# A change to a kernel

A Trainium2 kernel in raw Bass. Each change is traced through the code before it is run; then its result is given, and at the end why.

## The inputs

From the reference program:

~~~python
kernel_name = 'mk_perceiver_d1_seqx_r2_46bd22'
~~~

The reference program's inputs, by name, type and shape:

~~~text
x: float32 [16, 64, 2048]
ctx_4096: float32 [16, 1601, 2048]
L0_xattn_conv_w: float32 [1, 2, 7]
L0_xattn_bn_gamma: float32 [1]
L0_xattn_bn_beta: float32 [1]
L0_attn_wq: float32 [2048, 2048]
L0_attn_wk: float32 [2048, 512]
L0_attn_wv: float32 [2048, 512]
L0_attn_wo: float32 [2048, 2048]
L0_ffn_gate_w: float32 [8, 2048]
L0_ffn_base_w: float32 [2048, 2048]
L0_ffn_base_b: float32 [2048]
L0_ffn_lora_A: float32 [8, 16, 2048]
L0_ffn_lora_B: float32 [8, 2048, 16]
~~~

## The kernel

This version passes the check below. Parts that the changes do not touch are left out, as marked.

~~~python
import numpy as np
import concourse.bass as bass
import concourse.mybir as mybir
F32 = mybir.dt.float32
F32R = mybir.dt.float32r
BF16 = mybir.dt.bfloat16
ALU = mybir.AluOpType
ACT = mybir.ActivationFunctionType
AX = mybir.AxisListType
B, C, L, CM = 16, 64, 2048, 1601
K = 38
NT = 16
# ... lines 13 to 20 stand in the diff
    for p in range(128):
        if p >= 1:
            c[p - 1, C_SHL + p] = 1.0
        if p <= 126:
# ... lines 25 to 32 stand in the diff
    c[:, C_COS:C_COS + 64] = np.cos(ang)[:, d // 2].T
    c[:, C_SIN:C_SIN + 64] = np.where(d % 2 == 0, -1.0, 1.0)[:, None] * np.sin(ang)[:, d // 2].T
    e = np.arange(8)
    c[:, C_TRI:C_TRI + 64] = (e[None, :] < e[:, None]).astype(np.float32).reshape(1, 64)
# ... lines 37 to 42 stand in the diff
        self.q = {n: [] for n in ("vector", "scalar", "gpsimd", "tensor", "sync")}
        self.sem = {n: nc.alloc_semaphore("s_" + n) for n in ("vector", "scalar", "gpsimd", "tensor")}
        self.count = {n: 0 for n in self.sem}
        self.dcount = {}
    def op(self, eng, fn, waits):
        self.count[eng] += 1
        self.q[eng].append((waits, fn, self.sem[eng], 1))
        return (self.sem[eng], self.count[eng])
    def V(self, fn, *w):
        return self.op("vector", fn, w)
    def A(self, fn, *w):
        return self.op("scalar", fn, w)
    def P(self, fn, *w):
        return self.op("gpsimd", fn, w)
    def T(self, fn, *w):
        return self.op("tensor", fn, w)
    def D(self, eng, sem, out, in_, *w):
# ... lines 60 to 65 stand in the diff
            for t in waits:
# ... lines 67 to 75 stand in the diff
    x2d = nc.dram_tensor("x2d", [128, 2, NT, HT], F32).ap()
    base = (nc.sbuf_base + 63) // 64 * 64
    names = [0]
    def at(off, shape, dt=F32):
        names[0] += 1
        return nc.alloc_sbuf_tensor_at(f"t{names[0]}", [128] + shape, dt, offset=base + off)
    KB = 1024
    top = [128 * KB]
    def sb(shape, dt=F32):
        n = 1
        for s in shape:
            n *= s
        n *= 2 if dt == BF16 else 4
        off = top[0]
        top[0] += (n + 31) // 32 * 32
        return at(off, shape, dt)
    def sem(n):
        return nc.alloc_semaphore(n)
    XN = at(0, [2, NT, HT])
    ATH = at(0, [NT, HT], F32R)
    ATL = at(32 * KB, [NT, HT], F32R)
    AF0 = at(0, [NT, HT])
    AF1 = at(32 * KB, [NT, HT])
    XF0 = at(64 * KB, [NT, HT])
    XF1 = at(96 * KB, [NT, HT])
# ... lines 101 to 120 stand in the diff
    SB = [sb([HT]) for _ in range(2)]
    PTs = [sb([HT]) for _ in range(2)]
    qr_off = top[0]
    qr = [sb([HT]) for _ in range(2)]
# ... lines 125 to 166 stand in the diff
    d_ln = sem("d_ln")
    ones = cst[:, C_ONES:C_ONES + 128]
    ident = cst[:, C_ID:C_ID + 128]
    k_c = Q.D("sync", d_c, cst[:, :], cst_d)
    k_c = Q.D("sync", d_c, w16[:, 0:14], cw)
# ... lines 172 to 177 stand in the diff
    def bc(ap, n):
        return ap.rearrange("p (a n) -> p a n", a=1).to_broadcast([128, n, HT])
    def layernorm(x, scratch, bank, waits, bank_free):
        k = V(lambda e: e.tensor_reduce(R1[:, :], over_t(x[:, :, :]), AX.X, ALU.add), *waits)
        k = T(lambda e: e.matmul(bank[:, :], ones, R1[:, :], start=True, stop=True), k, bank_free, k_c)
        k = V(lambda e: e.tensor_scalar(Mn[:, :], bank[:, :], 1.0 / L, None, ALU.mult), k)
        a = V(lambda e: e.tensor_tensor(x[:, 0:11, :], x[:, 0:11, :], bc(Mn[:, :], 11), ALU.subtract), k)
        b = P(lambda e: e.tensor_tensor(x[:, 11:16, :], x[:, 11:16, :], bc(Mn[:, :], 5), ALU.subtract), k)
        k1 = A(lambda e: e.activation(scratch[:, 0:11, :], x[:, 0:11, :], ACT.Square), a)
        k2 = A(lambda e: e.activation(scratch[:, 11:16, :], x[:, 11:16, :], ACT.Square), b)
        k = V(lambda e: e.tensor_reduce(R1[:, :], over_t(scratch[:, :, :]), AX.X, ALU.add), k1, k2)
        k = T(lambda e: e.matmul(bank[:, :], ones, R1[:, :], start=True, stop=True), k)
        k = V(lambda e: e.tensor_scalar(Mn[:, :], bank[:, :], 1.0 / L, EPS, ALU.mult, ALU.add), k)
        bf = k
# ... lines 192 to 248 stand in the diff
    kl = T(lambda e: e.matmul(PA[1][:, 0:192].rearrange("p (g t) -> p g t", t=3), cst[:, C_SHL:C_SHL + 128],
                              st[:, :, 13:16], start=True, stop=True), k)
    kr = T(lambda e: e.matmul(PA[2][:, 0:192].rearrange("p (g t) -> p g t", t=3), cst[:, C_SHR:C_SHR + 128],
                              st[:, :, 0:3], start=True, stop=True), k)
    kl = V(lambda e: e.tensor_copy(Yp[:, :, 0:3], PA[1][:, 0:192].rearrange("p (g t) -> p g t", t=3)), kl)
    k = V(lambda e: e.tensor_copy(Yp[:, :, 19:22], PA[2][:, 0:192].rearrange("p (g t) -> p g t", t=3)), kr)
    Zf = Z[:, :, :].rearrange("p s (b t) -> p (s b) t", t=NT)
    for ch in range(2):
        for tap in range(7):
            src = Yp[:, ch * 32:ch * 32 + 32, tap:tap + 16]
# ... lines 259 to 263 left out
    def total(src, col):
        k1 = V(lambda e: e.tensor_reduce(sc[:, col + 2:col + 4], src, AX.X, ALU.add), k)
        k2 = T(lambda e: e.matmul(PA[1][:, 0:2], ones, sc[:, col + 2:col + 4], start=True, stop=True), k1)
# ... lines 267 to 274 left out
    k = V(lambda e: e.reciprocal(sc[:, 12:14], sc[:, 10:12]), k)
    for s in range(2):
        k = V(lambda e, s=s: e.tensor_scalar(Z[:, s, :], Z[:, s, :], sc[:, 12 + s:13 + s], w16[:, 14:15],
                                             ALU.mult, ALU.mult), k)
    k = V(lambda e: e.tensor_scalar(Z[:, :, :], Z[:, :, :], w16[:, 15:16], 0.0, ALU.add, ALU.max), k)
    k = A(lambda e: e.activation(Zt[:, :, :], Z[:, :, :], ACT.Exp, scale=-1.0), k)
    k = V(lambda e: e.tensor_scalar(Zt[:, :, :], Zt[:, :, :], 1.0, None, ALU.add), k)
    k = V(lambda e: e.reciprocal(A12[:, :, :], Zt[:, :, :]), k)
    k = V(lambda e: e.tensor_tensor(Dm, A12[:, 0, :].rearrange("p (b t) -> p b t", t=NT),
# ... lines 284 to 319 stand in the diff
        k = P(lambda e: e.tensor_tensor(ll, rr, hh.bitcast(F32), ALU.subtract), k, wst["wf"][s])
        wst["raw"][r] = k
        return s, k
    pend = []
    def order(items):
        for it in items:
            pend.append(it)
# ... lines 327 to 333 left out
    def project(X, xk, extra=None):
        i = pan[0] % 3
        pan[0] += 1
        bank = PA[i]
# ... lines 338 to 343 left out
            def fn(e, c=c, s=s, nk=nk):
                for q in range(nk):
                    kt = 4 * c + q
                    xh, xl = (XHx[:, kt, :], XLx[:, kt, :]) if c < 4 else (extra[0][:, :], extra[1][:, :])
                    e.matmul(bank[:, :], wh[s][:, q, :], xl, start=(c == 0 and q == 0), stop=False)
                    e.matmul(bank[:, :], wlo[s][:, q, :], xh, start=False, stop=False)
                    m = e.matmul(bank[:, :], wh[s][:, q, :], xh, start=False, stop=(c == total_ - 1 and q == nk - 1))
                return m
# ... lines 352 to 354 left out
    def wblock(w, nb, extra=False):
        src = w[nb]
        out_ = [(src[:, 4 * c:4 * c + 4, :], 4) for c in range(4)]
# ... lines 358 to 360 left out
    def lnsplit(x, scratch, hi, lo_, waits):
        i = pan[0] % 3
        pan[0] += 1
        k, bf_ = layernorm(x, scratch, PA[i], waits, pa_free[i])
        pa_free[i] = bf_
        a = V(lambda e: e.tensor_tensor(x[:, 0:11, :], x[:, 0:11, :], bc(Rs[:, :], 11), ALU.mult), k)
        b_ = P(lambda e: e.tensor_tensor(x[:, 11:16, :], x[:, 11:16, :], bc(Rs[:, :], 5), ALU.mult), k)
        a1 = A(lambda e: e.activation(hi[:, 0:8, :], x[:, 0:8, :], ACT.Copy), a)
# ... lines 369 to 375 stand in the diff
        sinb = cst[:, C_SIN:C_SIN + 64].rearrange("p (a n) -> p a n", a=1).to_broadcast([128, 8, 64])
        def v3(ap):
            return ap.rearrange("p (a n) -> p a n", n=64)
        a = V(lambda e: e.stream_shuffle(qs[:, :], bank[:, :], swap), k, rope_free[0])
        b_ = V(lambda e: e.tensor_tensor(v3(t1[:, :]), v3(bank[:, :]), cosb, ALU.mult), k, rope_free[0])
        c = P(lambda e: e.tensor_tensor(v3(qs[:, :]), v3(qs[:, :]), sinb, ALU.mult), a)
        d = P(lambda e: e.tensor_tensor(dst, t1[:, :], qs[:, :], ALU.add), b_, c, dst_free)
        rope_free[0] = d
        return d, b_
# ... lines 385 to 441 stand in the diff
        return b_
    def qkv_attention(X, xk, region_free, at_free):
        for nb in range(4):
            order(wblock(wqkv, 16 + nb))
        for nb in range(4):
            order(wblock(wqkv, 20 + nb))
        for nb in range(16):
            order(wblock(wqkv, nb))
# ... lines 450 to 457 left out
        def vturn(j, kx):
            def fn(e):
                for tb in range(4):
                    m = e.transpose(PT[j % 2][:, tb * 128:tb * 128 + 128], SB[j % 2][:, tb * 128:tb * 128 + 128], ident)
                return m
# ... lines 463 to 470 left out
            kx = V(lambda e, j=j, bank=bank: e.tensor_copy(SB[j % 2][:, :], bank[:, :]), k, st_["SB"][j % 2], region_free)
# ... lines 472 to 476 left out
        last = None
        for i in range(18):
            if i >= 2:
                pt = transpose_p(i - 2, sco.pop(i - 2))
            if i < 16:
# ... lines 482 to 486 left out
                kq, bf_ = rope(qr[i % 2][:, :], bank, k, st_["qr"][i % 2] or region_free)
                pa_free[pi] = bf_
                kqs = kq if i == 0 else kq
            if i >= 2:
                last = times_v(i - 2, pt, kvs[-1], at_free)
            if i >= 1 and i <= 16:
                sco[i - 1] = qk_scores(i - 1, kprev, kks[-1])
# ... lines 494 to 501 stand in the diff
        kst = None
        for nb in range(16):
            s = rcn[0] % 2
            rcn[0] += 1
            kr_ = Q.D("sync", d_rc[s], rc[s][:, :], x1d[:, h, nb, :], rc_free[s], k_sx1)
            i, bank, k = project(X, [xk])
            k = V(lambda e, s=s, bank=bank: e.tensor_tensor(ev[s][:, :], bank[:, :], rc[s][:, :], ALU.add), k, kr_, ev_free[s])
# ... lines 509 to 519 left out
        def fn(e):
            for tb in range(4):
                for kt in range(16):
                    xh = XHx[:, kt, tb * 128:tb * 128 + 128]
                    xl = XLx[:, kt, tb * 128:tb * 128 + 128]
                    o_ = b1[:, tb * 8:tb * 8 + 8]
                    e.matmul(o_, xl, gwh[:, kt, :], start=(kt == 0), stop=False)
                    e.matmul(o_, xh, gwl[:, kt, :], start=False, stop=False)
                    m = e.matmul(o_, xh, gwh[:, kt, :], start=False, stop=(kt == 15))
            return m
# ... lines 530 to 535 left out
        for tb in range(4):
# ... lines 537 to 567 left out
        i, bank, kp = project(X, [xk])
# ... lines 569 to 572 left out
    def ffn_half(h, X, xk, need, x2k):
# ... lines 574 to 576 left out
        for nb in range(16):
            s = rcn[0] % 2
            rcn[0] += 1
            kr_ = Q.D("sync", d_rc[s], rc[s][:, :], x2d[:, h, nb, :], rc_free[s], *x2k)
            i, bank, k = project(X, [xk], (lgh, lgl, kl_))
            k = V(lambda e, s=s, bank=bank, nb=nb: e.scalar_tensor_tensor(
                ev[s][:, :], bank[:, :], bbs[:, nb:nb + 1], rc[s][:, :], ALU.add, ALU.add), k, kr_, ev_free[s])
            pa_free[i] = k
            rc_free[s] = k
# ... lines 586 to 593 stand in the diff
    kat, kxd = qkv_attention(XX, [k], k_x1[1], k_x1[1])
    kl1 = Q.D("sync", d_ln, XF0[:, :, :], x1d[:, 1, :, :], k_sx1, kxd)
    k1 = lnsplit(XF0, XF1[:, :, :], XH_, XL_, [kl1])
    ks2, kwo = wo_half(0, AX2, kat)
    kat2, kxd2 = qkv_attention(XX, [k1], None, kwo)
    kl2 = Q.D("sync", d_ln, XF0[:, :, :], x2d[:, 0, :, :], *ks2, kxd2)
    k2 = lnsplit(XF0, XF1[:, :, :], XH_, XL_, [kl2])
# ... lines 601 to 606 left out
    with nc.Block() as block:
        @block.sync
        def _(e):
# ... lines 610 to 623 left out
def layout(x, ctx_4096, conv_w, gamma, beta, wq, wk, wv, wo, gate_w, base_w, base_b, lora_A, lora_B):
# ... lines 625 to 627 left out
    xt = ac(x.reshape(2, HT, 128, NT).transpose(2, 0, 3, 1))
    ctxT = ac(ctx.transpose(0, 2, 1))
# ... lines 630 to 632 left out
    wqkv = ac(w.reshape(128, NT, 24, 128).transpose(2, 0, 1, 3))
    wo_ = ac(f(wo)[cols, :].reshape(16, 128, 128, NT).transpose(3, 1, 0, 2))
    la = f(lora_A).reshape(128, L).T
    wl = ac(la.reshape(128, NT, 128))
    bw = f(base_w).T.reshape(128, NT, 128, NT).transpose(3, 0, 1, 2)
    lb = f(lora_B).transpose(0, 2, 1).reshape(128, 128, NT).transpose(2, 0, 1)
    wb = ac(np.concatenate([bw, lb[:, :, None, :]], axis=2))
    gw = ac(f(gate_w).T.reshape(128, NT, 8))
# ... lines 641 to 647 stand in the diff
    from concourse.bass_utils import run_bass_kernel_spmd
    arrays = layout(x, ctx_4096, L0_xattn_conv_w, L0_xattn_bn_gamma, L0_xattn_bn_beta, L0_attn_wq, L0_attn_wk,
                    L0_attn_wv, L0_attn_wo, L0_ffn_gate_w, L0_ffn_base_w, L0_ffn_base_b, L0_ffn_lora_A,
# ... lines 651 to 653 left out
    out = nc.dram_tensor("out", [128, 2, NT, HT], F32, kind="ExternalOutput").ap()
    build(nc, *args, out)
# ... lines 656 to 658 left out
~~~

## The check

Each version is built for the chip and then run in the instruction-level simulator with its race detector on. The run must end, and the outputs must be finite and agree with the reference within bounds. A version can fail by a data race, a semaphore race, a deadlock, NaN or inf, wrong values, a read of memory that it has not written, or a refusal by the build. The simulator fills memory that was never written with NaN and refuses most reads of bytes that still belong to an earlier tile. The race detector takes semaphore waits and drains, with what follows from them, as order. Queue order serves between TensorE's matmuls and transposes, except in the row-tile case below; on another engine it does not order a compute instruction's write after an earlier compute instruction's read, whatever the distance. It also counts as data races, when nothing orders them, two engines on one PSUM bank and 32-partition quadrant, reads included; two matmuls from different row tiles of one tiling mode into one bank and quadrant; and two Pool instructions in which different Q7 cores both read or both write the same 16 partitions, the cores being counted from each operand's start partition. A wait on an engine's compute instruction covers its earlier compute instructions. Most reads of SBUF or PSUM bytes last written under another tensor's name are refused, padding included.

## Change 1, to the kernel above

~~~diff
--- before.py
+++ after.py
@@ -13,8 +13,11 @@
 HT = 512
 HB = 8
 EPS = 1e-5
+FMAX = 3.4028234663852886e38
+TINY = 1e-20
+U32 = mybir.dt.uint32
 NEG = -1.0e30
-C_ONES, C_SHL, C_SHR, C_ID, C_MASK, C_COS, C_SIN, C_TRI, C_SEL, C_END = 0, 128, 256, 384, 512, 640, 704, 768, 832, 960
+C_ONES, C_SHL, C_SHR, C_ID, C_MASK, C_COS, C_SIN, C_TRI, C_SEL, C_IOTA, C_END = 0, 128, 256, 384, 512, 576, 640, 704, 768, 896, 960
 def constants():
     c = np.zeros((128, C_END), np.float32)
     c[:, C_ONES:C_ONES + 128] = 1.0
@@ -25,8 +28,8 @@
             c[p + 1, C_SHR + p] = 1.0
         c[p, C_ID + p] = 1.0
     q = np.arange(128)
-    ok = (q[:, None] // 64 == q[None, :] // 64) & (q[None, :] <= q[:, None])
-    c[:, C_MASK:C_MASK + 128] = np.where(ok, 0.0, NEG)
+    c[:, C_MASK:C_MASK + 64] = np.where(np.arange(64)[None, :] <= q[:, None] % 64, 0.0, NEG)
+    c[:, C_IOTA:C_IOTA + 64] = np.arange(64)[None, :]
     freqs = (np.float32(1.0) / np.float32(10000.0) ** (np.arange(0, 64, 2, dtype=np.float32) / np.float32(64))).astype(np.float32)
     ang = np.outer(np.arange(64, dtype=np.float32), freqs).astype(np.float32)
     d = q % 64
@@ -37,6 +40,9 @@
     for k in range(8):
         c[k, C_SEL + 16 * k:C_SEL + 16 * k + 16] = 1.0
     return c
+def row_numbers():
+    p, b, t = np.meshgrid(np.arange(128), np.arange(B), np.arange(NT), indexing="ij")
+    return (b * L + p * NT + t + 1).astype(np.float32).reshape(128, B * NT)
 class Queues:
     def __init__(self, nc):
         self.nc = nc
@@ -60,6 +66,8 @@
         self.dcount[sem] = self.dcount.get(sem, 0) + 16
         self.q[eng].append((w, lambda e: e.dma_start(out, in_), sem, 16))
         return (sem, self.dcount[sem])
+    def last(self, eng):
+        return (self.sem[eng], self.count[eng])
     def emit(self, eng, e):
         seen = {}
         for waits, fn, sem, inc in self.q[eng]:
@@ -67,9 +75,10 @@
                 if t is not None and seen.get(t[0], 0) < t[1]:
                     e.wait_ge(t[0], t[1])
                     seen[t[0]] = t[1]
-            if fn is not None:
-                fn(e).then_inc(sem, inc)
-def build(nc, ctxT, xT, cw, bn, cst_d, wqkv, wo, wl, wb, gw, bb, out):
+            if fn is None:
+                continue
+            fn(e).then_inc(sem, inc)
+def build(nc, ctxT, xT, cw, bn, cst_d, rn, wqkv, wo, wl, wb, gw, bb, out):
     Q = Queues(nc)
     V, A, P, T = Q.V, Q.A, Q.P, Q.T
     x1d = nc.dram_tensor("x1d", [128, 2, NT, HT], F32).ap()
@@ -101,20 +110,39 @@
     XL_ = at(64 * KB, [NT, HT], F32R)
     XH_ = at(96 * KB, [NT, HT], F32R)
     AL_ = ATL
-    NR = 3
-    RS = (2 * CM * 4 + 63) // 64 * 64
-    ring = [at(64 * KB + i * RS, [2, CM]) for i in range(NR)]
+    NR = 8
+    RS = (CM * 4 + 63) // 64 * 64
+    ring = [at(64 * KB + i * RS, [CM]) for i in range(NR)]
     o = 64 * KB + NR * RS
-    o = (o + 63) // 64 * 64
-    crc = at(o, [NT, C]); o += 4096
-    sbc = at(o, [NT, C]); o += 4096
-    tk = at(o, [2, 40]); o += 320
-    cnd = at(o, [2, C]); o += 512
-    gtb = at(o, [C]); o += 256
-    eqb = at(o, [C]); o += 256
-    prb = at(o, [C]); o += 256
-    sm = at(o, [8]); o += 64
-    assert o <= 128 * KB
+    Mb = []
+    for i in range(3):
+        Mb.append(at(o, [CM], BF16))
+        o += 3232
+    scr = at(o, [CM], BF16); o += 3232
+    L4 = at(o, [2, NT, 4])
+    dq = [at(o + 256 * y, [NT, 7], BF16) for y in range(2)]
+    o += 512
+    L2 = at(o, [2, NT, 2]); o += 256
+    nT = at(o, [2, 2]); o += 32
+    assert o <= 128 * KB, o
+    G = ring[0]
+    pend_ = at(64 * KB + RS + 3 * KB + 256, [1])
+    w256 = at(64 * KB + RS, [256])
+    oh = at(64 * KB + RS + KB, [256], U32)
+    c64 = at(64 * KB + RS + 2 * KB, [64])
+    eqb = at(64 * KB + RS + 2 * KB + 256, [64])
+    prb = at(64 * KB + RS + 2 * KB + 512, [64])
+    tk = at(64 * KB + RS + 2 * KB + 768, [40])
+    sm = at(64 * KB + RS + 3 * KB, [16])
+    idx = at(64 * KB + RS + 3 * KB + 64, [1], U32)
+    fl2 = at(64 * KB + RS + 3 * KB + 128, [4])
+    flu = at(64 * KB + RS + 3 * KB + 192, [2], U32)
+    ke = at(64 * KB + 2 * RS, [NT, C], U32)
+    kf2 = at(64 * KB + 3 * RS, [NT, C])
+    crc = [at(64 * KB + i * 4 * KB, [NT, C]) for i in range(2)]
+    sbc = [at(72 * KB + i * 4 * KB, [NT, C]) for i in range(2)]
+    jnk = at(80 * KB, [C])
+    Yp = at(88 * KB, [4 * B, 22])
     mask_off = top[0]
     kT = sb([4, HT])
     Vt = sb([4, HT])
@@ -125,42 +153,49 @@
     qs_off = top[0]
     qs = sb([HT])
     t1 = sb([HT])
-    assert top[0] - mask_off >= 32 * KB
-    mask = at(mask_off, [B, NT, C], BF16)
-    raw = [sb([4, 128]) for _ in range(3)]
+    raw = [sb([4, 128]) for _ in range(4)]
     wh = [sb([4, 128], F32R) for _ in range(4)]
     wlo = [sb([4, 128], F32R) for _ in range(4)]
+    rc = [sb([HT]) for _ in range(2)]
+    ev = [sb([HT]) for _ in range(2)]
+    assert top[0] - mask_off >= 64 * KB
+    cand = at(mask_off, [B, NT, C])
+    lsq = [at(mask_off + 60 * KB + 2 * KB * i, [HT]) for i in range(2)]
+    gwr = at(mask_off + 56 * KB, [NT, 8])
     cst = sb([C_END])
     Mn = sb([HT])
     Rs = sb([HT])
+    r1_off = top[0]
     R1 = sb([HT])
-    tx_off = top[0]
-    rc = [sb([HT]) for _ in range(2)]
-    ev = [sb([HT]) for _ in range(2)]
+    thr = at(r1_off, [B, NT])
+    cut = at(r1_off + KB, [B, NT])
     stat_off = top[0]
     stat = sb([4, B, NT])
+    flg = at(stat_off, [B, NT])
+    rid = at(stat_off + KB, [B, NT])
+    v8 = at(stat_off + 2 * KB, [2, NT, 8])
+    cnt = at(stat_off + 3 * KB, [3, 2, NT])
+    ins = at(stat_off + 3 * KB + 384, [3, 2, NT], U32)
+    identb = at(stat_off + 3 * KB + 768, [128], BF16)
     lgh = at(stat_off, [HT], F32R)
     lgl = at(stat_off + 2 * KB, [HT], F32R)
     t2 = at(qs_off, [HT])
-    gwr = sb([NT, 8])
     gwh = sb([NT, 8], F32R)
     gwl = sb([NT, 8], F32R)
     bbs = sb([NT])
     w16 = sb([16])
     sc = sb([160])
     assert top[0] <= nc.sbuf_usable_end - base, top[0]
-    Yp = at(64 * KB, [4 * B, 22])
-    Z = at(64 * KB + 4 * B * 22 * 4, [2, 256])
-    Zt = at(64 * KB + 4 * B * 22 * 4 + 2048, [2, 256])
-    A12 = at(64 * KB + 4 * B * 22 * 4 + 4096, [2, 256])
+    Z = at(88 * KB + 4 * B * 22 * 4, [2, 256])
+    Zt = at(88 * KB + 4 * B * 22 * 4 + 2048, [2, 256])
+    A12 = at(88 * KB + 4 * B * 22 * 4 + 4096, [2, 256])
     Dm = stat[:, 0, :, :]
     A2 = stat[:, 1, :, :]
-    tx = [at(tx_off + 4096 * i, [NT, C]) for i in range(2)]
     ps = [nc.alloc_psum_tensor(f"ps{i}", [128, 512], F32) for i in range(8)]
     PA, PS_, PT, PO = ps[0:3], ps[3:5], ps[5:7], ps[7]
     d_c = sem("d_c"); d_x = [sem("d_x0"), sem("d_x1")]
     d_r = [sem(f"d_r{i}") for i in range(NR)]
-    d_w = [sem(f"d_w{i}") for i in range(3)]
+    d_w = [sem(f"d_w{i}") for i in range(4)]
     d_xr = [sem("d_xr0"), sem("d_xr1")]
     d_s = sem("d_s"); d_s2 = sem("d_s2"); d_rc = [sem("d_rc0"), sem("d_rc1")]
     d_o = [sem("d_o0"), sem("d_o1")]
@@ -172,6 +207,7 @@
     k_c = Q.D("sync", d_c, w16[:, 14:16], bn)
     k_c = Q.D("sync", d_c, bbs[:, :], bb)
     k_c = Q.D("sync", d_c, gwr[:, :, :], gw)
+    k_c = Q.D("sync", d_c, rid[:, :, :], rn.rearrange("p (b t) -> p b t", t=NT))
     k_x = [Q.D("sync", d_x[h], XN[:, h, :, :], xT[:, h, :, :]) for h in range(2)]
     def over_t(ap):
         return ap.rearrange("p t n -> p n t")
@@ -192,57 +228,277 @@
         k = A(lambda e: e.activation(R1[:, :], Mn[:, :], ACT.Sqrt), k)
         k = V(lambda e: e.reciprocal(Rs[:, :], R1[:, :]), k)
         return k, bf
-    k_xn = []
-    bf = None
-    for h in range(2):
-        x = XN[:, h, :, :]
-        k, bf = layernorm(x, (XF0 if h == 0 else XF1)[:, :, :], PA[0], [k_x[h]] + k_xn, bf)
-        a = V(lambda e, x=x: e.tensor_tensor(x[:, 0:11, :], x[:, 0:11, :], bc(Rs[:, :], 11), ALU.mult), k)
-        b = P(lambda e, x=x: e.tensor_tensor(x[:, 11:16, :], x[:, 11:16, :], bc(Rs[:, :], 5), ALU.mult), k)
-        k_xn += [a, b]
-    freed = [None] * NR
-    free_all = None
-    k_prev = k_xn[-2]
-    k_cs = None
-    k_tile = None
+    kgh = A(lambda e: e.activation(gwh[:, :, :], gwr[:, :, :], ACT.Copy), k_c)
+    k_gw = V(lambda e: e.tensor_tensor(gwl[:, :, :], gwr[:, :, :], gwh[:, :, :].bitcast(F32), ALU.subtract), kgh)
+    k_idb = V(lambda e: e.tensor_copy(identb[:, :], ident), k_c)
+    def ln0():
+        sq = [None, None]
+        b0 = None
+        for h in range(2):
+            x = XN[:, h, :, :]
+            def total_of(e, x=x):
+                for t in range(NT):
+                    m = e.matmul(ps[6][:, :], ones, x[:, t, :], start=(t == 0), stop=(t == NT - 1))
+                return m
+            k = T(total_of, k_x[h], k_c, b0)
+            km = A(lambda e: e.activation(Mn[:, :], ps[6][:, :], ACT.Copy, scale=1.0 / L), k,
+                   Q.last("gpsimd") if h else None)
+            for t in range(NT):
+                xt = x[:, t, :]
+                k1 = P(lambda e, xt=xt: e.tensor_tensor(xt, xt, Mn[:, :], ALU.subtract), km)
+                k2 = P(lambda e, xt=xt, t=t: e.tensor_tensor(lsq[t % 2][:, :], xt, xt, ALU.mult), k1, sq[t % 2])
+                yield
+                sq[t % 2] = T(lambda e, t=t: e.matmul(ps[7][:, :], ones, lsq[t % 2][:, :],
+                                                      start=(t == 0), stop=(t == NT - 1)), k2, b0 if t == 0 else None)
+            k = V(lambda e: e.tensor_scalar(Mn[:, :], ps[7][:, :], 1.0 / L, EPS, ALU.mult, ALU.add), sq[1])
+            b0 = k
+            k = A(lambda e: e.activation(Mn[:, :], Mn[:, :], ACT.Sqrt), k)
+            k = V(lambda e: e.reciprocal(Rs[:, :], Mn[:, :]), k)
+            for t in range(NT):
+                xt = x[:, t, :]
+                P(lambda e, xt=xt: e.tensor_tensor(xt, xt, Rs[:, :], ALU.mult), k)
+                if t % 2:
+                    yield
+        yield
+    NG = B * NT // 2
+    bankf = [None] * 6
+    bankn = [0]
+    mbf = [None] * 3
+    mbn = [0]
+    freed = [[] for _ in range(NR)]
+    kl, kA, kB, kC, kD, kv8 = {}, {}, {}, {}, {}, {}
+    kcp = {}
+    SHRINK = float(np.float32(1.0) - np.float32(2.0 ** -24))
+    k_scr = [None]
+    k_thr = V(lambda e: e.memset(thr[:, :, :], FMAX))
+    k_cut = V(lambda e: e.memset(cut[:, :, :], float(C)))
+    small_free = [[], []]
+    def where(n):
+        return n // NT % 2, n % NT
+    def load(n):
+        s = n % NR
+        b, t = n // NT, n % NT
+        kl[n] = Q.D("sync", d_r[s], ring[s][:, :], ctxT[b].rearrange("(p t) c -> p t c", t=NT)[:, t, :], *freed[s])
+    def cand_copy(n):
+        b, t = n // NT, n % NT
+        kcp[n] = P(lambda e, n=n, b=b, t=t: e.tensor_copy(cand[:, b, t, :], ring[n % NR][:, 0:C]), kl[n],
+                   k_gw if b >= 14 else None, k_ln0[0] if b == 15 else None)
+    def stage_a(g):
+        for n in (2 * g, 2 * g + 1):
+            y, t = where(n)
+            if t == 0:
+                for w in small_free[y]:
+                    pass
+            k = V(lambda e, n=n, y=y, t=t: e.max(v8[:, y, t, :], ring[n % NR][:, 0:C]), kl[n], *small_free[y])
+        y, t = where(2 * g)
+        k = V(lambda e, y=y, t=t, g=g: e.tensor_scalar(nT[:, g % 2, :], v8[:, y, t:t + 2, 3], TINY, -1.0,
+                                                       ALU.max, ALU.mult), k, kA.get(g - 2))
+        for n in (2 * g, 2 * g + 1):
+            y, t = where(n)
+            k_scr[0] = A(lambda e, n=n, y=y, t=t, g=g: e.activation(
+                scr[:, :], ring[n % NR][:, :], ACT.Sign, bias=nT[:, g % 2, n % 2:n % 2 + 1], scale=SHRINK,
+                accum_out=cnt[:, 0, y, t:t + 1]), k, k_scr[0])
+        kA[g] = k_scr[0]
+    def count(n, step, sc_ap, kw):
+        m = mbn[0] % 3
+        mbn[0] += 1
+        q = bankn[0] % 6
+        bankn[0] += 1
+        y, t = where(n)
+        k = V(lambda e, m=m, n=n: e.tensor_scalar(Mb[m][:, :], ring[n % NR][:, :], sc_ap, None, ALU.is_gt), kw, mbf[m])
+        kc = k
+        def fn(e, m=m, q=q):
+            for c in range(13):
+                w = min(128, CM - 128 * c)
+                mm = e.matmul(ps[q][:, 0:w], identb[:, :], Mb[m][:, 128 * c:128 * c + w], start=(c == 0), stop=(c == 12))
+            return mm
+        k = T(fn, k, bankf[q], k_idb)
+        mbf[m] = k
+        return q, k, kc, (y, t, step)
+    def gather_counts(lst):
+        for q, k, _, (y, t, step) in lst:
+            k_scr[0] = bankf[q] = A(lambda e, q=q, y=y, t=t, step=step: e.activation(
+                scr[:, 0:128], ps[q][:, 0:128], ACT.Copy, accum_out=cnt[:, step, y, t:t + 1]), k, k_scr[0])
+        return k_scr[0]
+    def narrow(y, t, step, bound, kin, dst, src, half):
+        k = V(lambda e: e.tensor_scalar(ins[:, step, y, t:t + 2], cnt[:, step, y, t:t + 2], bound, None, ALU.is_lt), kin)
+        V(lambda e: e.tensor_copy(dst, src[:, :, 0:half]))
+        k = Q.last("vector")
+        w = ins[:, step, y, t:t + 2].rearrange("p (a n) -> p a n", n=1).to_broadcast([128, 2, half])
+        return V(lambda e: e.copy_predicated(dst, w, src[:, :, half:2 * half]), k)
+    cB, cC = {}, {}
+    def stage_b(g):
+        y, t = where(2 * g)
+        k = narrow(y, t, 0, 2.0 * K - CM - 1.0, kA[g], L4[:, y, t:t + 2, :], v8[:, y, t:t + 2, :], 4)
+        cB[g] = [count(n, 1, L4[:, y, n % NT, 1:2], k) for n in (2 * g, 2 * g + 1)]
+    def stage_c(g):
+        y, t = where(2 * g)
+        k = narrow(y, t, 1, float(K), kB[g], L2[:, y, t:t + 2, :], L4[:, y, t:t + 2, :], 2)
+        cC[g] = [count(n, 2, L2[:, y, n % NT, 0:1], k) for n in (2 * g, 2 * g + 1)]
+        for i, n in enumerate((2 * g, 2 * g + 1)):
+            freed[n % NR] = [cC[g][i][2], kcp[n]]
+    def stage_d(b):
+        y = b % 2
+        i1, i2, i3 = (ins[:, s_, y, :] for s_ in range(3))
+        v4, f = v8[:, y, :, 3], flg[:, b, :]
+        k = V(lambda e: e.tensor_scalar(i3, cnt[:, 2, y, :], float(K), None, ALU.is_lt), kC[(b + 1) * NT // 2 - 1])
+        k = V(lambda e: e.copy_predicated(thr[:, b, :], i1, v4), k)
+        k = V(lambda e: e.copy_predicated(thr[:, b, :], i2, L4[:, y, :, 1]), k)
+        k = V(lambda e: e.copy_predicated(thr[:, b, :], i3, L2[:, y, :, 0]), k)
+        r0, r1 = cnt[:, 0, y, :], cnt[:, 1, y, :]
+        e7 = dq[y]
+        k = V(lambda e: e.tensor_tensor(f, i1, i2, ALU.mult), k)
+        k = V(lambda e: e.tensor_tensor(f, f, i3, ALU.mult), k)
+        k = V(lambda e: e.scalar_tensor_tensor(r0, v4, TINY, i1, ALU.is_lt, ALU.mult), k)
+        k = V(lambda e: e.tensor_tensor(f, f, r0, ALU.max), k)
+        k = V(lambda e: e.tensor_scalar(i1, v4.bitcast(U32), 0x7FFFFF, None, ALU.bitwise_and), k)
+        k = V(lambda e: e.tensor_scalar(r0, i1, float(0x7FFFFF), None, ALU.is_equal), k)
+        k = V(lambda e: e.tensor_tensor(f, f, r0, ALU.max), k)
+        k = V(lambda e: e.tensor_tensor(e7[:, :, :], v8[:, y, :, 0:7], v8[:, y, :, 1:8], ALU.is_equal), k)
+        k = V(lambda e: e.tensor_reduce(r1, e7[:, :, :], AX.X, ALU.max), k)
+        k = V(lambda e: e.tensor_tensor(f, f, r1, ALU.max), k)
+        small_free[y] = [k]
+        return k
+    bg = ln0()
+    k_ln0 = [None]
+    next_load = 0
+    for n in range(NR):
+        load(n)
+    next_load = NR
+    for i in range(NG + 3):
+        if i < NG:
+            stage_a(i)
+            cand_copy(2 * i)
+            cand_copy(2 * i + 1)
+        for _ in range(2):
+            if bg is not None and next(bg, 1) == 1:
+                bg = None
+                k_ln0[0] = Q.last("gpsimd")
+        if 1 <= i <= NG:
+            stage_b(i - 1)
+        if 2 <= i <= NG + 1:
+            stage_c(i - 2)
+            for n in (2 * (i - 2), 2 * (i - 2) + 1):
+                if n + NR < B * NT:
+                    load(n + NR)
+        if 1 <= i <= NG:
+            kB[i - 1] = gather_counts(cB[i - 1])
+        if 2 <= i <= NG + 1:
+            kC[i - 2] = gather_counts(cC[i - 2])
+        if i >= 3 and (i - 3) % 8 == 7:
+            k_d = stage_d((i - 3) // 8)
+    k_srch = k_d
+    k_scp = Q.last("gpsimd")
+    f_s, h_s, g_s, gd_s, w_s = sem("f_s"), sem("h_s"), sem("g_s"), sem("gd_s"), sem("w_s")
+    rows = ctxT.rearrange("b l c -> (b l) c")
+    def chain(e):
+        n = [0]
+        def do(ins_):
+            n[0] += 1
+            ins_.then_inc(w_s, 1)
+            e.wait_ge(w_s, n[0])
+        return do
+    thf, ctf, flf, rif = (x_[:, :, :].rearrange("p b t -> p (b t)") for x_ in (thr, cut, flg, rid))
+    def pick(e, do):
+        do(e.tensor_reduce(fl2[:, 0:1], flf, AX.X, ALU.max))
+        do(e.tensor_tensor(w256[:, :], flf, rif, ALU.mult))
+        do(e.tensor_reduce(sm[:, 8:9], w256[:, :], AX.X, ALU.max))
+        do(e.tensor_scalar(sm[:, 9:10], sm[:, 8:9], -1.0, 0.0, ALU.add, ALU.max))
+        do(e.tensor_copy(idx[:, :], sm[:, 9:10]))
+        e.sem_clear(w_s)
+        e.sem_inc(f_s, 1)
+    def open_rows_v(e):
+        do = chain(e)
+        do(e.memset(fl2[:, :], 0.0))
+        do(e.memset(sm[:, 10:11], -FMAX))
+        do(e.memset(sm[:, 11:12], 0.0))
+        pick(e, do)
+        def head():
+            e.wait_ge(h_s, 1)
+            e.sem_clear(h_s)
+            return e.value_load(flu[0:1, 0:1])
+        with e.While(head):
+            e.wait_ge(gd_s, 1)
+            e.sem_clear(gd_s)
+            do = chain(e)
+            do(e.tensor_copy(c64[:, :], G[:, 0:C]))
+            for r in range(5):
+                do(e.max(tk[:, 8 * r:8 * r + 8], G[:, :]))
+                if r < 4:
+                    do(e.match_replace(G[:, :], tk[:, 8 * r:8 * r + 8], G[:, :], -FMAX))
+            T38 = tk[:, K - 1:K]
+            do(e.tensor_scalar(w256[:, 0:40], tk[:, :], T38, None, ALU.is_gt, ALU.add, accum_out=sm[:, 0:1]))
+            do(e.tensor_scalar(sm[:, 1:2], sm[:, 0:1], -1.0, float(K), ALU.mult, ALU.add))
+            do(e.tensor_scalar(eqb[:, :], c64[:, :], T38, None, ALU.is_equal))
+            do(e.tensor_tensor_scan(prb[:, :], cst[:, C_ONES:C_ONES + C], eqb[:, :], 0.0, ALU.mult, ALU.add))
+            do(e.tensor_scalar(eqb[:, :], prb[:, :], sm[:, 1:2], None, ALU.is_le, ALU.add, accum_out=sm[:, 2:3]))
+            do(e.tensor_scalar(sm[:, 3:4], sm[:, 2:3], float(C), None, ALU.is_lt))
+            do(e.tensor_tensor(fl2[:, 1:2], fl2[:, 1:2], sm[:, 3:4], ALU.max))
+            do(e.tensor_scalar(oh[:, :], rif, sm[:, 8:9], None, ALU.is_equal))
+            do(e.copy_predicated(thf, oh[:, :], T38.to_broadcast([128, 256])))
+            do(e.copy_predicated(ctf, oh[:, :], sm[:, 2:3].to_broadcast([128, 256])))
+            do(e.copy_predicated(flf, oh[:, :], sm[:, 11:12].to_broadcast([128, 256])))
+            pick(e, do)
+        with e.If(e.value_load(flu[0:1, 1:2])):
+            do = chain(e)
+            for b in range(B):
+                cb = cand[:, b, :, :]
+                tb = thr[:, b, :].rearrange("p (t a) -> p t a", a=1).to_broadcast([128, NT, C])
+                ub = cut[:, b, :].rearrange("p (t a) -> p t a", a=1).to_broadcast([128, NT, C])
+                io = cst[:, C_IOTA:C_IOTA + C].rearrange("p (a c) -> p a c", a=1).to_broadcast([128, NT, C])
+                do(e.tensor_tensor(kf2[:, :, :], cb, tb, ALU.is_equal))
+                do(e.tensor_tensor(ke[:, :, :], io, ub, ALU.is_ge))
+                do(e.tensor_tensor(ke[:, :, :], ke[:, :, :], kf2[:, :, :], ALU.mult))
+                do(e.copy_predicated(cb, ke[:, :, :], sm[:, 10:11].rearrange("p (a n) -> p a n", n=1)
+                                     .to_broadcast([128, NT, C])))
+            e.sem_clear(w_s)
+        return e.tensor_copy(sm[:, 12:13], sm[:, 11:12])
+    def open_rows_p(e):
+        def head():
+            e.wait_ge(f_s, 1)
+            e.sem_clear(f_s)
+            e.partition_all_reduce(fl2[:, 2:4], fl2[:, 0:2], 128, bass.bass_isa.ReduceOp.max).then_inc(g_s, 1)
+            e.wait_ge(g_s, 1)
+            e.tensor_copy(flu[:, :], fl2[:, 2:4]).then_inc(g_s, 1)
+            e.wait_ge(g_s, 2)
+            e.sem_clear(g_s)
+            e.sem_inc(h_s, 1)
+            return e.value_load(flu[0:1, 0:1])
+        with e.While(head):
+            e.indirect_dma_start(G[:, :], None, rows, bass.IndirectOffsetOnAxis(ap=idx[:, 0:1], axis=0))\
+                .then_inc(d_g, 16)
+            e.wait_ge(d_g, 16)
+            e.dma_reset(range(d_g.num, d_g.num + 1))
+            e.sem_clear(d_g)
+            e.sem_inc(gd_s, 1)
+        return e.memset(pend_[:, :], 0.0)
+    d_g = sem("d_g")
+    k_open = V(open_rows_v, k_srch, k_scr[0], k_scp, Q.last("tensor"))
+    k_pool = P(open_rows_p)
+    cb_free = [None, None]
+    k_st = []
     for b in range(B):
-        for tp in range(8):
-            s = (b * 8 + tp) % NR
-            k_l = Q.D("sync", d_r[s], ring[s][:, :, :],
-                      ctxT[b].rearrange("(p t) c -> p t c", t=NT)[:, 2 * tp:2 * tp + 2, :], freed[s], *k_xn)
-            for u in range(2):
-                t = 2 * tp + u
-                r = ring[s][:, u, :]
-                kc = A(lambda e, r=r, u=u: e.activation(cnd[:, u, :], r[:, 0:C], ACT.Copy), k_l, k_tile)
-                k = kc
-                for i in range(5):
-                    k = V(lambda e, r=r, i=i, u=u: e.max(tk[:, u, 8 * i:8 * i + 8], r), k, k_l)
-                    if i < 4:
-                        k = V(lambda e, r=r, i=i, u=u: e.match_replace(r, tk[:, u, 8 * i:8 * i + 8], r, -3.0e38), k)
-                freed[s] = k
-                thr = tk[:, u, K - 1:K]
-                k = V(lambda e, thr=thr, u=u: e.tensor_scalar(prb[:, 0:40], tk[:, u, :], thr, None, ALU.is_gt, ALU.add,
-                                                         accum_out=sm[:, 0:1]), k)
-                k = V(lambda e: e.tensor_scalar(sm[:, 1:2], sm[:, 0:1], -1.0, float(K), ALU.mult, ALU.add), k)
-                k = V(lambda e, thr=thr, u=u: e.tensor_scalar(eqb[:, :], cnd[:, u, :], thr, None, ALU.is_equal), k)
-                k = V(lambda e, thr=thr, u=u: e.tensor_scalar(gtb[:, :], cnd[:, u, :], thr, None, ALU.is_gt), k)
-                k = V(lambda e: e.tensor_tensor_scan(prb[:, :], cst[:, C_ONES:C_ONES + C], eqb[:, :], 0.0,
-                                                     ALU.mult, ALU.add), k)
-                k = V(lambda e: e.scalar_tensor_tensor(prb[:, :], prb[:, :], sm[:, 1:2], eqb[:, :],
-                                                       ALU.is_le, ALU.mult), k)
-                k = V(lambda e, b=b, t=t: e.tensor_tensor(mask[:, b, t, :], prb[:, :], gtb[:, :], ALU.add), k)
-                k_tile = k
+        y = b % 2
         xb = XN[:, b // HB, :, (b % HB) * C:(b % HB) * C + C]
-        mb = mask[:, b, :, :]
-        k1 = P(lambda e, xb=xb, mb=mb: e.tensor_tensor(crc[:, :, :], mb, xb, ALU.mult), k_tile, k_cs)
-        k2 = P(lambda e, xb=xb: e.tensor_tensor(sbc[:, :, :], xb, crc[:, :, :], ALU.subtract), k1)
-        V(lambda e, b=b: e.tensor_reduce(stat[:, 0, b, :], crc[:, :, :], AX.X, ALU.max), k1)
-        V(lambda e, b=b: e.tensor_reduce(stat[:, 1, b, :], sbc[:, :, :], AX.X, ALU.max), k2)
-        V(lambda e, b=b: e.tensor_reduce(stat[:, 2, b, :], crc[:, :, :], AX.X, ALU.add), k1)
-        k_cs = V(lambda e, b=b: e.tensor_reduce(stat[:, 3, b, :], sbc[:, :, :], AX.X, ALU.add), k2)
-    k_ph1 = k_cs
+        cb = cand[:, b, :, :]
+        tb = thr[:, b, :].rearrange("p (t a) -> p t a", a=1).to_broadcast([128, NT, C])
+        k = V(lambda e, cb=cb, tb=tb: e.tensor_tensor(cb, cb, tb, ALU.is_ge), k_open, k_pool)
+        k1 = P(lambda e, xb=xb, cb=cb, y=y: e.tensor_tensor(crc[y][:, :, :], cb, xb, ALU.mult), k, *(cb_free[y] or []))
+        k2 = P(lambda e, xb=xb, y=y: e.tensor_tensor(sbc[y][:, :, :], xb, crc[y][:, :, :], ALU.subtract), k1)
+        for t in range(NT):
+            ka = A(lambda e, b=b, y=y, t=t: e.activation(jnk[:, :], crc[y][:, t, :], ACT.Copy,
+                                                         accum_out=stat[:, 2, b, t:t + 1]), k1, k_scr[0])
+            k_scr[0] = ka
+        k_st.append((b, y, k1, k2, ka))
+        if b >= 1 or b == B - 1:
+            for (b_, y_, k1_, k2_, ka_) in ([k_st[b - 1]] if b < B - 1 else k_st[b - 1:]):
+                V(lambda e, b=b_, y=y_: e.tensor_reduce(stat[:, 0, b, :], crc[y][:, :, :], AX.X, ALU.max), k1_)
+                V(lambda e, b=b_, y=y_: e.tensor_reduce(stat[:, 1, b, :], sbc[y][:, :, :], AX.X, ALU.max), k2_)
+                k_cs = V(lambda e, b=b_, y=y_: e.tensor_reduce(stat[:, 3, b, :], sbc[y][:, :, :], AX.X, ALU.add), k2_)
+                cb_free[y_] = [k_cs, ka_]
+    k_cs2 = k_scr[0]
     Y4 = Yp[:, :, :].rearrange("p (f b) t -> p f b t", f=4)
-    k = V(lambda e: e.tensor_scalar(stat[:, 2, :, :], stat[:, 2, :, :], 1.0 / C, C / K, ALU.mult, ALU.mult), k_cs)
+    k = V(lambda e: e.tensor_scalar(stat[:, 2, :, :], stat[:, 2, :, :], 1.0 / C, C / K, ALU.mult, ALU.mult), k_cs, k_cs2)
     k = V(lambda e: e.tensor_scalar(stat[:, 3, :, :], stat[:, 3, :, :], 1.0 / C, C / (C - K), ALU.mult, ALU.mult), k)
     st = stat[:, :, :, :].rearrange("p f b t -> p (f b) t")
     kk = V(lambda e: e.tensor_copy(Yp[:, :, 3:19], st), k)
@@ -284,36 +540,33 @@
                                     A12[:, 1, :].rearrange("p (b t) -> p b t", t=NT), ALU.subtract), k)
     k_g = V(lambda e: e.tensor_copy(A2, A12[:, 1, :].rearrange("p (b t) -> p b t", t=NT)), k)
     k_xr = [Q.D("sync", d_xr[h], (XF0, XF1)[h][:, :, :], xT[:, h, :, :], k_g) for h in range(2)]
-    last = None
     k_x1 = []
-    free = [None, None]
+    adds = []
     for b in range(B):
         h = b // HB
         xr = (XF0, XF1)[h][:, :, (b % HB) * C:(b % HB) * C + C]
         xb = XN[:, h, :, (b % HB) * C:(b % HB) * C + C]
         dm = Dm[:, b, :].rearrange("p (t a) -> p t a", a=1).to_broadcast([128, NT, C])
         a2 = A2[:, b, :].rearrange("p (t a) -> p t a", a=1).to_broadcast([128, NT, C])
-        u = tx[b % 2][:, :, :]
-        mb = mask[:, b, :, :]
-        k = V(lambda e, u=u, mb=mb, dm=dm: e.tensor_tensor(u, mb, dm, ALU.mult), k_g, free[b % 2])
+        u = cand[:, b, :, :]
+        k = V(lambda e, u=u, dm=dm: e.tensor_tensor(u, u, dm, ALU.mult), k_g)
         k = V(lambda e, u=u, a2=a2: e.tensor_tensor(u, u, a2, ALU.add), k)
         k = P(lambda e, u=u, xb=xb: e.tensor_tensor(u, u, xb, ALU.mult), k)
-        if last:
-            lu, lx, lk, lh, lb = last
-            free[lb] = V(lambda e, lu=lu, lx=lx: e.tensor_tensor(lx, lx, lu, ALU.add), lk, k_xr[lh])
-            if b == HB:
-                k_x1.append(free[lb])
-        last = (u, xr, k, h, b % 2)
-    lu, lx, lk, lh, lb = last
-    k_x1.append(V(lambda e: e.tensor_tensor(lx, lx, lu, ALU.add), lk, k_xr[1]))
+        adds.append((u, xr, k, h))
+        if b > 0 or b == B - 1:
+            for lu, lx, lk, lh in adds[:len(adds) if b % HB == HB - 1 else -1]:
+                kx = V(lambda e, lu=lu, lx=lx: e.tensor_tensor(lx, lx, lu, ALU.add), lk, k_xr[lh])
+            adds = adds[len(adds):] if b % HB == HB - 1 else adds[-1:]
+        if b % HB == HB - 1:
+            k_x1.append(kx)
     k_sx1 = [Q.D("sync", d_s, x1d[:, h, :, :], (XF0, XF1)[h][:, :, :], k_x1[h]) for h in range(2)]
     k_sx1 = k_sx1[1]
     NH_ = len(wh)
-    wst = {"n": 0, "raw": [None] * 3, "wf": [None] * NH_}
+    wst = {"n": 0, "raw": [k_x1[1]] * 4, "wf": [k_x1[1]] * NH_}
     def chunk(src, nk):
         n = wst["n"]
         wst["n"] += 1
-        r, s = n % 3, n % NH_
+        r, s = n % 4, n % NH_
         k = Q.D("sync", d_w[r], raw[r][:, 0:nk, :], src, wst["raw"][r])
         rr, hh, ll = raw[r][:, 0:nk, :], wh[s][:, 0:nk, :], wlo[s][:, 0:nk, :]
         k = A(lambda e: e.activation(hh, rr, ACT.Copy), k, wst["wf"][s])
@@ -369,7 +622,7 @@
         a2_ = A(lambda e: e.activation(hi[:, 8:16, :], x[:, 8:16, :], ACT.Copy), a, b_)
         V(lambda e: e.tensor_tensor(lo_[:, 0:8, :], x[:, 0:8, :], hi[:, 0:8, :].bitcast(F32), ALU.subtract), a1)
         return V(lambda e: e.tensor_tensor(lo_[:, 8:16, :], x[:, 8:16, :], hi[:, 8:16, :].bitcast(F32), ALU.subtract), a2_)
-    maskc = cst[:, C_MASK:C_MASK + 128].rearrange("p (a n) -> p a n", a=1).to_broadcast([128, 4, 128])
+    maskc = cst[:, C_MASK:C_MASK + 64].rearrange("p (a n) -> p a n", a=1).to_broadcast([128, 8, 64])
     swap = [i ^ 1 for i in range(32)]
     def rope(dst, bank, k, dst_free):
         cosb = cst[:, C_COS:C_COS + 64].rearrange("p (a n) -> p a n", a=1).to_broadcast([128, 8, 64])
@@ -385,57 +638,52 @@
     rope_free = [None]
     st_ = {"S": [None] * 2, "PT": [None] * 2, "O": None, "SB": [None] * 2, "PTs": [None] * 2, "qr": [None] * 2}
     def qk_scores(i, kq, kk_):
-        j = i // 4
-        toks = []
-        for s in range(2):
-            def fn(e, s=s):
-                for pr in range(4):
-                    m = e.matmul(PS_[s][:, pr * 128:pr * 128 + 128],
-                                 qr[i % 2][64 * s:64 * s + 64, pr * 128:pr * 128 + 128],
-                                 kT[64 * s:64 * s + 64, j, pr * 128:pr * 128 + 128], start=True, stop=True)
-                return m
-            k = T(fn, kq, kk_, st_["S"][s])
-            if s == 1:
-                st_["qr"][i % 2] = k
-            p3 = SB[s][:, :].rearrange("p (a n) -> p a n", n=128)
-            s3 = PS_[s][:, :].rearrange("p (a n) -> p a n", n=128)
-            b0 = 16 + s * 16
-            k = V(lambda e, p3=p3, s3=s3: e.scalar_tensor_tensor(p3, s3, 0.125, maskc, ALU.mult, ALU.add), k, st_["SB"][s])
-            st_["S"][s] = k
-            k = V(lambda e, p3=p3, b0=b0: e.tensor_reduce(sc[:, b0:b0 + 4], p3, AX.X, ALU.max), k)
-            mx = sc[:, b0:b0 + 4].rearrange("p (a n) -> p a n", n=1).to_broadcast([128, 4, 128])
-            k = V(lambda e, p3=p3, mx=mx: e.tensor_tensor(p3, p3, mx, ALU.subtract), k)
-            k = A(lambda e, s=s: e.activation(SB[s][:, :], SB[s][:, :], ACT.Exp), k)
-            k = V(lambda e, p3=p3, b0=b0: e.tensor_reduce(sc[:, b0 + 4:b0 + 8], p3, AX.X, ALU.add), k)
-            k = V(lambda e, b0=b0: e.reciprocal(sc[:, b0 + 8:b0 + 12], sc[:, b0 + 4:b0 + 8]), k)
-            rr = sc[:, b0 + 8:b0 + 12].rearrange("p (a n) -> p a n", n=1).to_broadcast([128, 4, 128])
-            k = P(lambda e, p3=p3, rr=rr: e.tensor_tensor(p3, p3, rr, ALU.mult), k)
-            toks.append(k)
-        return toks
-    def transpose_p(i, toks):
-        out_ = []
-        for s in range(2):
-            def fn(e, s=s):
-                for pr in range(4):
-                    m = e.transpose(PT[s][:, pr * 128:pr * 128 + 128], SB[s][:, pr * 128:pr * 128 + 128], ident)
-                return m
-            k = T(fn, toks[s], st_["PT"][s])
-            st_["SB"][s] = k
-            k = A(lambda e, s=s: e.activation(PTs[s][:, :], PT[s][:, :], ACT.Copy), k, st_["PTs"][s])
-            st_["PT"][s] = k
-            out_.append(k)
-        return out_
-    def times_v(i, toks, kv, at_free):
-        j = i // 4
-        def fn(e, s):
+        j, s = i // 4, i % 2
+        def fn(e):
+            for bb_ in range(HB):
+                for hf in range(2):
+                    r = slice(64 * hf, 64 * hf + 64)
+                    c = slice(64 * bb_, 64 * bb_ + 64)
+                    m = e.matmul(PS_[s][r, c], qr[s][r, c], kT[r, j, c], start=True, stop=True)
+            return m
+        k = T(fn, kq, kk_, st_["S"][s])
+        st_["qr"][s] = k
+        p3 = SB[s][:, :].rearrange("p (a n) -> p a n", n=64)
+        s3 = PS_[s][:, :].rearrange("p (a n) -> p a n", n=64)
+        b0 = 16 + s * 32
+        k = V(lambda e: e.scalar_tensor_tensor(p3, s3, 0.125, maskc, ALU.mult, ALU.add), k, st_["SB"][s])
+        st_["S"][s] = k
+        k = V(lambda e: e.tensor_reduce(sc[:, b0:b0 + 8], p3, AX.X, ALU.max), k)
+        mx = sc[:, b0:b0 + 8].rearrange("p (a n) -> p a n", n=1).to_broadcast([128, 8, 64])
+        k = V(lambda e: e.tensor_tensor(p3, p3, mx, ALU.subtract), k)
+        k = A(lambda e: e.activation(SB[s][:, :], SB[s][:, :], ACT.Exp), k)
+        k = V(lambda e: e.tensor_reduce(sc[:, b0 + 8:b0 + 16], p3, AX.X, ALU.add), k)
+        k = V(lambda e: e.reciprocal(sc[:, b0 + 16:b0 + 24], sc[:, b0 + 8:b0 + 16]), k)
+        rr = sc[:, b0 + 16:b0 + 24].rearrange("p (a n) -> p a n", n=1).to_broadcast([128, 8, 64])
+        return V(lambda e: e.tensor_tensor(p3, p3, rr, ALU.mult), k)
+    def transpose_p(i, tok):
+        s = i % 2
+        def fn(e):
             for pr in range(4):
-                m = e.matmul(PO[64 * s:64 * s + 64, pr * 128:pr * 128 + 128],
-                             Vt[:, pr, (2 * j + s) * 64:(2 * j + s) * 64 + 64],
-                             PTs[s][:, pr * 128:pr * 128 + 128], start=True, stop=True)
+                m = e.transpose(PT[s][:, pr * 128:pr * 128 + 128], SB[s][:, pr * 128:pr * 128 + 128], ident)
             return m
-        for s in range(2):
-            k = T(lambda e, s=s: fn(e, s), toks[s], kv, st_["O"] if s == 0 else None)
-            st_["PTs"][s] = k
+        k = T(fn, tok, st_["PT"][s])
+        st_["SB"][s] = k
+        k = A(lambda e: e.activation(PTs[s][:, :], PT[s][:, :], ACT.Copy), k, st_["PTs"][s])
+        st_["PT"][s] = k
+        return k
+    def times_v(i, tok, kv, at_free):
+        j, s = i // 4, i % 2
+        def fn(e):
+            for bb_ in range(HB):
+                pr, r = bb_ // 2, slice(64 * (bb_ % 2), 64 * (bb_ % 2) + 64)
+                for hf in range(2):
+                    m = e.matmul(PO[64 * hf:64 * hf + 64, 64 * bb_:64 * bb_ + 64],
+                                 Vt[r, pr, (2 * j + hf) * 64:(2 * j + hf) * 64 + 64],
+                                 PTs[s][r, pr * 128 + 64 * hf:pr * 128 + 64 * hf + 64], start=True, stop=True)
+            return m
+        k = T(fn, tok, kv, st_["O"])
+        st_["PTs"][s] = k
         a = A(lambda e: e.activation(ATH[:, i, :], PO[:, :], ACT.Copy), k, at_free)
         b_ = V(lambda e: e.tensor_tensor(ATL[:, i, :], PO[:, :], ATH[:, i, :].bitcast(F32), ALU.subtract), a)
         st_["O"] = b_
@@ -494,8 +742,8 @@
             kprev = kq
         return last, k_x_done
     rcn = [0]
-    rc_free = [None, None]
-    ev_free = [None, None]
+    rc_free = [k_x1[1]] * 2
+    ev_free = [k_x1[1]] * 2
     def wo_half(h, X, xk):
         for nb in range(16):
             order(wblock(wo, nb))
@@ -586,8 +834,6 @@
             ev_free[s] = Q.D("sync", d_o[s], out[:, h, nb, :], ev[s][:, :], k)
         return k
     Zg = at(qr_off, [544])
-    ka = A(lambda e: e.activation(gwh[:, :, :], gwr[:, :, :], ACT.Copy), k_c)
-    k_gw = V(lambda e: e.tensor_tensor(gwl[:, :, :], gwr[:, :, :], gwh[:, :, :].bitcast(F32), ALU.subtract), ka)
     XX = (XH_, XL_)
     AX2 = (ATH, ATL)
     k = lnsplit(XF0, AF0[:, :, :], XH_, XL_, [k_sx1])
@@ -641,7 +887,7 @@
     bb = ac(f(base_b).reshape(128, NT))
     cw = ac(np.broadcast_to(f(conv_w).reshape(1, 14), (128, 14)))
     bn = ac(np.broadcast_to(np.concatenate([f(gamma), f(beta)]).reshape(1, 2), (128, 2)))
-    return dict(ctxT=ctxT, xT=xt, cw=cw, bn=bn, cst=constants(), wqkv=wqkv, wo=wo_, wl=wl, wb=wb, gw=gw, bb=bb)
+    return dict(ctxT=ctxT, xT=xt, cw=cw, bn=bn, cst=constants(), rn=row_numbers(), wqkv=wqkv, wo=wo_, wl=wl, wb=wb, gw=gw, bb=bb)
 def kernel(x, ctx_4096, L0_xattn_conv_w, L0_xattn_bn_gamma, L0_xattn_bn_beta, L0_attn_wq, L0_attn_wk, L0_attn_wv,
            L0_attn_wo, L0_ffn_gate_w, L0_ffn_base_w, L0_ffn_base_b, L0_ffn_lora_A, L0_ffn_lora_B):
     import concourse.bacc as bacc
~~~

### Trace

1. Hunks in order.
- Constants: C_MASK shrinks to 64 columns, C_IOTA is added, `row_numbers` gives `rn`. Queues: `last` is added.
- Buffers: ring of 8 row tiles [CM], `Mb`, `scr`, `L4`, `dq`, `L2`, `nT`; scratch aliases over ring bytes; `cand` over the attention buffers; `thr`/`cut` over R1; `flg`/`rid`/`v8`/`cnt`/`ins`/`identb` over stat; 4 raw slots.
- First layernorm becomes generator `ln0` on ps[6], ps[7].
- Selection becomes threshold search, stages a to d, PSUM banks 0–5.
- `open_rows_v`/`open_rows_p`: dynamic loops with f_s, h_s, g_s, gd_s, w_s, d_g.
- Crossing statistics use `cand`; the second pass works in place.
- Attention: scores, transposes and products on 64-row blocks, banks PS_, PT, PO.
- Gate weight split moves to the front; `rn` joins the inputs.

2. Space. The attention block is kT 8, Vt 8, SB 4, PTs 4, qr 4, qs 2, t1 2 = 32 KB, then raw 8, wh 8, wlo 8, rc 4, ev 4 = 64 KB, so `assert top[0] - mask_off >= 64 * KB` holds exactly. The tail is 3840 + 6144 + 4096 + 512 + 512 + 64 + 64 + 640 = 15872 bytes, so top is 212480, against 212992 for 208 KiB. The Trainium skill gives about 208 KiB usable; the exact `base` is not printed, and 512 bytes remain for it. The ring ends at 51712 above 64 KB; three Mb and scr bring 64640, dq 65152, L2 65408, nT 65440, under 65536.

3. `L4 = at(o, [2, NT, 4])` does not advance `o`, so `dq[y]` lies on `L4[:, y]`. Is an L4 value lost? Stage_d reads `L4[:, y, :, 1]` into thr before it writes `e7`, all chained by `k`. The next writer of L4[y] is batch b+2, whose `e.max` waits on `small_free[y]`, the last instruction of stage_d. Each pair of L4 rows is then rewritten by `tensor_copy(dst, ...)` before a read. The alias is sound.

4. Search order. `V(lambda e: e.tensor_copy(dst, src[:, :, 0:half]))` has no wait of its own. The V instruction before it waits on `kin`: in stage_b that is kA[g], behind nT and the two max writes; in stage_c kB[g], behind the counts that read L4. The source is therefore complete, and the old destination readers lie behind small_free. The copy_predicated waits on `Q.last("vector")`. That closes.

5. Ring slots. First trip: loads 0–7. Stage_c(0) at i = 2 sets `freed` to the third count and kcp, then load 8 reuses slot 0. Did the ScalarE Sign read finish? The third count waits on kB, whose count waits on kA, the Sign pass; closed. Last trip: i = 130 gives (i-3) = 127, stage_d(15). Counts take four banks a trip out of six; a bank reused on the next trip was already given an A token by gather_counts. Mb has the T token.

6. ln0. lsq overlaps cand batch 15 and gwr batch 14. The copies wait on `k_ln0[0]` and `k_gw`. There are 49 yields at two a trip, so ln0 ends near trip 25, long before trip 120. Mn for h = 1 waits on the last Pool instruction, and its own chain then guards Rs. Banks 6 and 7 are outside the six count banks.

7. Open rows. V ends pick with all increments waited, clears w_s and raises f_s; Pool clears f_s, reduces fl2, copies flu, raises h_s; V clears h_s. A second f_s increment needs gd_s, which follows Pool's clear of f_s. d_g is waited to 16 before its clear. G is written only after f_s and read after gd_s. Can the two loops differ in trip count? Both heads load `flu[0:1, 0:1]` after the same reduction, so they end together. No unordered increment shows.

8. Statistics. `k` waits k_open and k_pool; k_open waits the last tensor instruction and k_scr, so writing stat over identb, cnt and v8 is ordered. crc[y] waits cb_free[y]: at b = 2 it holds batch 0's readers. stat is fully written before use. raw and wh start from k_x1[1], after the last cand read.

9. qk_scores. For hf 0 the operands sit on partitions 0–63 and the output on PS_[s][0:64]; for hf 1 on 64–127 and PS_[s][64:128]. Two row tiles share the bank. Do they meet in a quadrant? Row tile 0 writes only quadrants 0 and 1, row tile 64 only 2 and 3, for every bb_. The Trainium skill's PSUM page says different quadrants of one bank may be accessed together, so this is clean. Each is `start=True, stop=True`, with no accumulation to clear.

10. times_v. The contraction was over 128 partitions; it is now over `r = slice(64 * (bb_ % 2), 64 * (bb_ % 2) + 64)`, with output `PO[64 * hf:64 * hf + 64, 64 * bb_:64 * bb_ + 64]`. Here the output partitions follow hf and the row tile follows bb_, so the pairing of step 9 is gone.
- bb_ = 0, hf = 0: operands on 0–63, row tile 0; output PO[0:64, 0:64], quadrants 0–1.
- bb_ = 0, hf = 1: row tile 0; output PO[64:128, 0:64], quadrants 2–3.
- bb_ = 1, hf = 0: operands on 64–127, row tile 64; output PO[0:64, 64:128], quadrants 0–1 again.
- bb_ = 7, hf = 1: row tile 64, quadrants 2–3.
PO is one [128, 512] fp32 tensor, one bank.

11. Does anything order bb_ = 0 against bb_ = 1? All sixteen matmuls are emitted inside one `fn`; only the last returned `m` carries an increment, and waits stand only before the first (`tok, kv, st_["O"]`). Queue order does not serve across row tiles. The columns are disjoint, but the conflict goes by bank and quadrant. The Trainium skill's PSUM page says different row tiles cannot access one bank at the same time, that software must keep them apart, and that this raises an error at four or more columns; here there are 64. Both matmuls use 64 by 64 tiles, one tiling mode. The path runs on the first times_v of the first attention half, whatever the data.

12. Remaining: transpose_p uses full 128-partition operands, one bank per slot, guarded by st_["PT"]. The scores' maskc at C_MASK takes 64 columns per block and sc reaches index 71 of 160. These close.

13. Weighing: the search and the open-row loops show ordered accesses. The tight space figure rests on an unseen base and is only possible. The row-tile conflict in PO is certain in the printed code, met in the first half of attention. The forecast is a data race there, between matmuls of bb_ = 0 and bb_ = 1 on PO.

Verdict before the run: it fails with a data race (chance of passing: 5 in 100).

### Result

The version failed with a data race.

~~~text
PsumBankConflict: PSUM bank conflict (core 0): PE WRITE(ps7) and the earlier PE WRITE(ps7) both use PSUM bank 7, partitions 0-31, and nothing orders them: the earlier instruction is PE instruction #7291 and engine PE is only synchronized with PE instructions through #7242. PSUM collision: two Tensor Engine matmuls from different row tiles (stationary operands at SBUF partitions 0 and 64, tiling mode 64x64) write the same PSUM bank quadrant (partitions 0-63 and 0-63) without ordering. The PE array runs different row tiles of one tiling mode concurrently; on trn2 this is NRT error 1004 (PSUM_COLLISION) at 4 or more fp32 columns per matmul and silently wrong sums at 1-2 columns.
Prior Instruction I-22665 :  PE Matmult wait:S[s_scalar]>=1080 out=[dt.float32@ps7_set:[[512, 64], [1, 64]]] in=[dt.float32@t50_98_set:[[512, 64], [1, 64]], dt.float32@t47_95_set:[[2048, 64], [1, 64]]] start_tensor_calc=True stop_tensor_calc=True tile_size=(64, 64) tile_position=(0, 0) 
Current Instruction I-22667 :  PE Matmult out=[dt.float32@ps7_set+64:[[512, 64], [1, 64]]] in=[dt.float32@t50_98_set+32768:[[512, 64], [1, 64]], dt.float32@t47_95_set+131072:[[2048, 64], [1, 64]]] start_tensor_calc=True stop_tensor_calc=True tile_size=(64, 64) tile_position=(64, 0) 
~~~

## Trying a fix

Steps 10 and 11 found it. The message's ps7 is PO: the prior matmul, tile_position (0, 0), is bb_ = 0, and the current one, tile_position (64, 0), writing at ps7+64, is bb_ = 1. Both have hf = 0, in one `fn`. A TensorE wait must stand between the row tiles.

~~~diff
--- before.py
+++ after.py
@@ -675,6 +675,6 @@
     def times_v(i, tok, kv, at_free):
         j, s = i // 4, i % 2
-        def fn(e):
-            for bb_ in range(HB):
+        def fn(e, par):
+            for bb_ in range(par, HB, 2):
                 pr, r = bb_ // 2, slice(64 * (bb_ % 2), 64 * (bb_ % 2) + 64)
                 for hf in range(2):
@@ -683,5 +683,6 @@
                                  PTs[s][r, pr * 128 + 64 * hf:pr * 128 + 64 * hf + 64], start=True, stop=True)
             return m
-        k = T(fn, tok, kv, st_["O"])
+        k = T(lambda e: fn(e, 0), tok, kv, st_["O"])
+        k = T(lambda e: fn(e, 1), k)
         st_["PTs"][s] = k
         a = A(lambda e: e.activation(ATH[:, i, :], PO[:, :], ACT.Copy), k, at_free)
~~~

The eight even-bb_ matmuls use row tile 0 and the last increments s_tensor; the eight odd ones start only after that count. The ScalarE read and `st_["PTs"][s]` take the second token, which covers both groups, and `st_["O"]` orders the next call. No bank or SBUF byte is added, and the wait looks backward, so it cannot deadlock. The scores keep row tiles in separate quadrants. A later fault hidden in unprinted gate or output code remains the main risk. Chance of passing: 85 in 100.

The patched version passed the check.

The run confirms that the wait between the even and odd `bb_` groups closes the fault, and no hidden fault showed; the patched version was not run on a chip. The patch cures it and keeps the 64-row blocks, giving up the overlap of the two row tiles inside a product. "A TensorE wait must stand between the row tiles" is too strong: a separate bank for each row tile would also serve, but `ps[0:3], ps[3:5], ps[5:7], ps[7]` leaves none free.

## Why change 1 failed

The deciding rule is in the message and on the PSUM page of the Trainium skill: different row tiles of one tiling mode may not access one bank and quadrant at once, and queue order does not hold them apart. Disjoint columns do not help. In the earlier passing kernel each of these products contracted over all 128 partitions, so there was no second row tile. A chip would show the fault too: at this width the skill page and the message give error 1004.

The trace in hindsight. Steps 10 and 11 decided it, and they hold. The message confirms the tiling mode that step 11 states. The byte sums of step 2 recount: 15872 for the tail, 212480 for the top, 512 left under 208 KiB. The build accepted the version, so the space doubt is settled for the simulator's build. Step 9's clean reading of the scores stands: the patched version keeps the printed `PS_[s][r, c]` lines, which pair row tile and output partitions by `hf`, and it passed. Step 1 lists the transposes among the 64-row blocks, but `transpose_p` takes all 128 partitions in 128-column blocks, as step 12 says; nothing in the verdict turns on it. Step 12 rested partly on callers that are left out. The trace named no second fault, and the passing run showed none.

To carry over. When a matmul is cut from 128 contraction rows to smaller row tiles, list row tile, bank and output partitions for each instruction. Two row tiles of one tiling mode that reach the same bank and quadrant need separate banks, separate quadrants, or a wait or an explicit drain between them, even with disjoint columns on one queue.
